# A change to a kernel

A Trainium2 kernel in raw Bass. Each change is traced through the code before it is run; then its result is given, and at the end why.

## The inputs

From the reference program:

~~~python
kernel_name = 'mk_cond_seq_d2_seqx_r8_b1f871'
~~~

The reference program's inputs, by name, type and shape:

~~~text
x: float32 [2, 512, 128]
cond_1024: float32 [2, 128]
L0_cond_norm1_w: float32 [128]
L0_cond_film1_w: float32 [128, 256]
L0_cond_film1_b: float32 [256]
L0_cond_q_w: float32 [128, 128]
L0_cond_q_b: float32 [128]
L0_cond_k_w: float32 [128, 128]
L0_cond_k_b: float32 [128]
L0_cond_v_w: float32 [128, 128]
L0_cond_v_b: float32 [128]
L0_cond_proj_w: float32 [128, 128]
L0_cond_proj_b: float32 [128]
L0_cond_norm2_w: float32 [128]
L0_cond_film2_w: float32 [128, 256]
L0_cond_film2_b: float32 [256]
L0_cond_mlp_w1: float32 [128, 512]
L0_cond_mlp_b1: float32 [512]
L0_cond_mlp_w2: float32 [512, 128]
L0_cond_mlp_b2: float32 [128]
L1_cond_W_ada: float32 [128, 128]
L1_cond_b_ada: float32 [128]
L1_cond_ln1_g: float32 [128]
L1_cond_ln1_b: float32 [128]
L1_cond_Wqkv: float32 [3072, 128]
L1_cond_qn_g: float32 [64]
L1_cond_qn_b: float32 [64]
L1_cond_kn_g: float32 [64]
L1_cond_kn_b: float32 [64]
L1_cond_Wout: float32 [128, 1024]
L1_cond_mlp_g: float32 [128]
L1_cond_mlp_b: float32 [128]
L1_cond_Wgate: float32 [8, 128]
L1_cond_fc1s: float32 [8, 512, 128]
L1_cond_b1s: float32 [8, 512]
L1_cond_fc2s: float32 [8, 128, 512]
L1_cond_b2s: float32 [8, 128]
~~~

## The kernel

This version passes the check below. Parts that the changes do not touch are left out, as marked.

~~~python
from contextlib import ExitStack
import concourse.bass as bass
from concourse import mybir
P = 128
F32 = mybir.dt.float32
F32R = mybir.dt.float32r
BF16 = mybir.dt.bfloat16
I32 = mybir.dt.int32
ALU = mybir.AluOpType
ACT = mybir.ActivationFunctionType
AX = mybir.AxisListType.X
BYTES = {F32: 4, F32R: 4, BF16: 2, I32: 4}
# ... lines 13 to 19 left out
def wait(eng, semaphore, value):
    if isinstance(value, int) and value <= 0:
        return
    eng.wait_ge(semaphore, value)
def spread(ap, shape):
    return ap.unsqueeze(len(shape) - 1).to_broadcast(shape)
def film_attention_then_expert_choice(
# ... lines 27 to 30 left out
    B, N, D = x.shape
    TOK = B * N
    TC = TOK // P
    NC = N // P
    HD = qn_g.shape[0]
    H = Wqkv.shape[0] // 3 // HD
    WC = Wqkv.shape[0] // P
    KC = H * HD // P
    HID = mlp_w1.shape[1]
    HC = HID // P
    E, DD, _ = fc1s.shape
    CAP = TOK // E
# ... lines 43 to 49 stand in the diff
    CANDS = (1 << DIGIT) - 1
    DIGITS = BITS // DIGIT
    NOWHERE = 255.0
    assert D == P and CAP == P and B == 2 and NC == 4 and HD == 64 and HC == DC == 4 and E == 8
    ctx = ExitStack()
    with ctx:
# ... lines 56 to 65 left out
        def sem(name):
            return ctx.enter_context(nc.semaphore(name))
        pair0 = ctx.enter_context(nc.psum_tensor("pair0", [P, 2, 512], F32))
        bank = [pair0[:, 0, :], pair0[:, 1, :]]
        bank += [ctx.enter_context(nc.psum_tensor(f"bank{i}", [P, 512], F32)) for i in range(2, 4)]
        pair4 = ctx.enter_context(nc.psum_tensor("pair4", [P, 2, 512], F32))
        bank += [pair4[:, 0, :], pair4[:, 1, :]]
        pair = ctx.enter_context(nc.psum_tensor("pair", [P, 2, 512], F32))
        bank += [pair[:, 0, :], pair[:, 1, :]]
        keep = Area((nc.sbuf_base + 31) // 32 * 32)
        ident = keep("ident", [P, P])
        ones_bf = keep("ones_bf", [P, P], BF16)
        before_bf = keep("before_bf", [P, P], BF16)
        iota_row = keep("iota_row", [P, P])
# ... lines 80 to 85 stand in the diff
        cols = keep("cols", [P, NROWS])
        affine = keep("affine", [P, 3, 2, B])
        silu = keep("silu", [P, 3, B])
        x_att = keep("x_att", [P, TC, D])
        wout_T = keep("wout_T", [P, KC, D])
        wgate_T = keep("wgate_T", [P, E])
        table_call = keep("table_call", [P, 2])
        centre = keep("centre", [P, TC])
        sumsq = keep("sumsq", [P, TC])
        meansq = keep("meansq", [P, TC])
        rstd = keep("rstd", [P, TC])
# ... lines 97 to 137 left out
        loop = Area(max(early.at, experts.at))
        w_start = loop.at
        w_hi = loop("w_hi", [P, H, 2 * HD + D], F32R)
        w_lo = loop("w_lo", [P, H, 2 * HD + D], F32R)
        loop2_start = loop.at
        qk_sq = loop("qk_sq", [P, NC, 2, HD])
        qk_ss = loop("qk_ss", [P, NC, 2])
        qk_ms = loop("qk_ms", [P, NC, 2])
# ... lines 146 to 161 stand in the diff
        onehot_T = moe("onehot_T", [P, E, TOK], F32R)
        tn = moe2("tn", [P, TC, D])
        tn_hi = moe2("tn_hi", [P, TC, D], F32R)
        tn_lo = moe2("tn_lo", [P, TC, D], F32R)
# ... lines 166 to 194 left out
        early_in, late_in, film1_in, film2_in, wada_in, x_loaded, qkv_in, bcast_in, mlp_in, wqkv_in, wout_in, fc_in = (
            sem(n) for n in ("early_in", "late_in", "film1_in", "film2_in", "wada_in", "x_loaded", "qkv_in", "bcast_in", "mlp_in",
                             "wqkv_in", "wout_in", "fc_in"))
        proj_in = sem("proj_in")
        consts = sem("consts")
        act_step, dve_step, pool_step = sem("act_step"), sem("dve_step"), sem("pool_step")
        cols_T, cols_ready, cond_exp, silu_ready, film1_done, ada_done, affine_ready = (
            sem(n) for n in ("cols_T", "cols_ready", "cond_exp", "silu_ready", "film1_done",
                             "ada_done", "affine_ready"))
        norm_in, norm_sq, norm_ss, norm_rstd, norm_done, norm_T, h_act, h_dve, h_split = (
            sem(n) for n in ("norm_in", "norm_sq", "norm_ss", "norm_rstd", "norm_done", "norm_T",
                             "h_act", "h_dve", "h_split"))
        xpb_ready, xmb_ready = sem("xpb_ready"), sem("xmb_ready")
        qkv0_done, q0_ready, k0_ready, v0_ready = (
            sem(n) for n in ("qkv0_done", "q0_ready", "k0_ready", "v0_ready"))
        s0_done, max0_done, exp0_done, p0_ready, pT0_done, pT0_copied, o0_done, o0_copied, proj0_done, mid_ready = (
            sem(n) for n in ("s0_done", "max0_done", "exp0_done", "p0_ready", "pT0_done", "pT0_copied",
                             "o0_done", "o0_copied", "proj0_done", "mid_ready"))
        u0_done, gelu0_done, y0_done = sem("u0_done"), sem("gelu0_done"), sem("y0_done")
        wT_done, wT_copied, w_split = (sem(n) for n in ("wT_done", "wT_copied", "w_split"))
        centring_ready, centre_ready = sem("centring_ready"), sem("centre_ready")
        qkv_done, sq_done, ss_done, rstd_done, normed, v_taken, v_placed = (
            sem(n) for n in ("qkv_done", "sq_done", "ss_done", "rstd_done", "normed", "v_taken", "v_placed"))
        kqT_done, kq_affine, highs_done, lows_done, q_hi_moved, split_done, o_normed = (
            sem(n) for n in ("kqT_done", "kq_affine", "highs_done", "lows_done", "q_hi_moved", "split_done",
# ... lines 220 to 227 stand in the diff
        tn_means, tn_ss, tn_scale, tn_done, tn_high, tn_diff, tn_split = (
            sem(n) for n in ("tn_means", "tn_ss", "tn_scale", "tn_done", "tn_high", "tn_diff", "tn_split"))
        digit_step, cmp_done, count_done = sem("digit_step"), sem("cmp_done"), sem("count_done")
        masks_ready, ranks_done, taken_ready, slots_done, slots_ready, hots_done, gate_split = (
            sem(n) for n in ("masks_ready", "ranks_done", "taken_ready", "slots_done", "slots_ready",
                             "hots_done", "gate_split"))
        fcT_done, fcT_copied = sem("fcT_done"), sem("fcT_copied")
        xg_done, xg_ready, wslot_done, wslot_ready, hotT_done, hotT_copied = (
            sem(n) for n in ("xg_done", "xg_ready", "wslot_done", "wslot_ready", "hotT_done",
                             "hotT_copied"))
        w_rows_done, w_rows_copied = sem("w_rows_done"), sem("w_rows_copied")
        sum_copied, sumT_done = sem("sum_copied"), sem("sumT_done")
        fc1_done, gelu_done, fc2_done, y_ready, sum_done, final_ready, stored = (
            sem(n) for n in ("fc1_done", "gelu_done", "fc2_done", "y_ready", "sum_done", "final_ready",
                             "stored"))
        def banks_of(p):
            return {1: pair0, 3: pair4}.get(p, pair) if isinstance(p, int) else pair
        def in_banks(p):
# ... lines 246 to 272 stand in the diff
        def weight_bank(n):
            return bank[7] if n < QK_BANKS + WOUT_BANKS else bank[5 + n % 2]
        def weight_part(t, n):
            if n < QK_BANKS:
                kind, h0 = (1, 0)[n * 4 // KC], n * 8 % H
                return t[:, h0:h0 + 8, kind * HD:kind * HD + HD]
            m = n - QK_BANKS - WOUT_BANKS
            h0 = m // 2 * 8
            return t[:, h0:h0 + 8, 2 * HD:2 * HD + D].rearrange("p (k t) d -> p t k d", t=2)[:, m % 2, :, :]
        def weight_psum(n):
            return weight_bank(n)[:, :].rearrange("p (h d) -> p h d", d=HD if n < QK_BANKS else D)
# ... lines 284 to 301 left out
        def _(sp):
# ... lines 303 to 319 left out
            sp.wait_ge(qkv_done, 1)
# ... lines 321 to 324 left out
            sp.dma_start(b2_all[:, :, :], b2s.unsqueeze(0).to_broadcast([P, E, D])).then_inc(fc_in, 16)
            for half in range(2):
                sp.wait_ge(final_ready, half + 1)
                sp.dma_start(out[half].rearrange("(c p) d -> p c d", p=P),
                             final[:, half * NC:half * NC + NC, :]).then_inc(stored, 16)
            sp.wait_ge(stored, 32)
        @block.gpsimd
        def _(pool):
            steps = [0]
            def link(ins):
                steps[0] += 1
                ins.then_inc(pool_step, 1)
                pool.wait_ge(pool_step, steps[0])
            link(pool.memset(ident[:, :], 0.0))
            pool.affine_select(out=ident[:, :], in_=ident[:, :], compare_op=ALU.not_equal, fill=1.0, base=0,
                               pattern=[[-1, P]], channel_multiplier=1).then_inc(consts, 1)
            pool.memset(minus_half[:, :], -0.5).then_inc(consts, 1)
            link(pool.memset(ones_bf[:, :], 1.0))
# ... lines 343 to 345 left out
                      allow_small_or_imprecise_dtypes=True).then_inc(consts, 1)
            pool.wait_ge(consts, 4)
            link(pool.memset(centring[:, :], 0.0))
            link(pool.memset(centring[0:HD, 0:HD], -1.0 / HD))
# ... lines 350 to 357 stand in the diff
                link(pool.tensor_scalar(meansq[:, at], sumsq[:, at], 1.0 / D, eps, ALU.mult, ALU.add))
                pool.tensor_tensor(rstd[:, at], meansq[:, at], minus_half[:, at], ALU.pow).then_inc(norm_rstd, 1)
            norm_scale(0, 0, EPS0)
            norm_scale(0, 1, EPS0)
            pool.wait_ge(x_loaded, 16)
            pool.wait_ge(bcast_in, 48)
# ... lines 364 to 369 stand in the diff
                at = slice(b * NC, b * NC + NC)
                pool.wait_ge(norm_done, 3 + b)
                pool.tensor_tensor(x_mid[:, at, :], x_mid[:, at, :],
                                   mb0[:, :].unsqueeze(1).to_broadcast([P, NC, D]), ALU.add).then_inc(xmb_ready, 1)
            norm_scale(2, 0, EPS1)
            def piece_scale(p, lows_before):
                wait(pool, ss_done, p + 1)
                wait(pool, normed, p)
                wait(pool, lows_done, 2 * lows_before)
# ... lines 379 to 400 stand in the diff
            pool.wait_ge(centre_ready, 1)
            pool.tensor_tensor(xn[:, at, :], x_att[:, at, :], spread(centre[:, at], [P, NC, D]), ALU.add)\
# ... lines 403 to 412 stand in the diff
            pool.tensor_tensor(shift[:, :], centre[:, :], rstd[:, :], ALU.mult).then_inc(tn_scale, 1)
        @block.scalar
        def _(act):
# ... lines 416 to 424 left out
            act.activation(silu[:, 0, :], cols[:, 0:B], ACT.Exp, scale=-1.0).then_inc(cond_exp, 1)
            def into_h(k):
# ... lines 427 to 429 left out
                act.activation(h_T[:, 0:N], bank[1][:, :], ACT.Identity, bias=affine[:, k, 1, 0:1],
                               scale=affine[:, k, 0, 0:1]).then_inc(h_act, 1)
# ... lines 432 to 436 left out
            def turned0(g):
                act.wait_ge(pT0_done, g + 1)
                wait(act, o0_done, g - 1)
                act.activation(pT0[:, g % 2, :, :].rearrange("p c n -> p (c n)"), bank[3 + g % 2][:, :],
                               ACT.Copy).then_inc(pT0_copied, 1)
            def copy_weights(n):
                act.wait_ge(wT_done, n + 1)
                if n < QK_BANKS or n >= QK_BANKS + WOUT_BANKS:
                    act.activation(weight_part(w_hi, n), weight_psum(n), ACT.Copy).then_inc(wT_copied, 1)
                else:
                    m = n - QK_BANKS
                    act.activation(wout_T[:, 4 * m:4 * m + 4, :].rearrange("p c d -> p (c d)"),
                                   weight_bank(n)[:, :], ACT.Copy).then_inc(wT_copied, 1)
            for g in range(TC):
                act.wait_ge(max0_done, g + 1)
                wait(act, pT0_done, g - 1)
                act.activation(p0[:, g % 2, :], bank[1 + g % 2][:, :], ACT.Exp, bias=soft0[:, g, 0:1],
                               accum_out=soft0[:, g, 1:2]).then_inc(exp0_done, 1)
# ... lines 455 to 469 left out
            def gelu0(n):
                b, c = n // HC, n % HC
                act.wait_ge(u0_done, n + 1)
                act.activation(u0[:, c, b * N:b * N + N], bank[3 + n % 2][:, :], ACT.Gelu,
                               bias=col("mlp_b1", c)).then_inc(gelu0_done, 1)
# ... lines 475 to 479 left out
            act.activation(wgate_T[:, :], bank[6][:, 0:E], ACT.Copy).then_inc(wT_copied, 1)
# ... lines 481 to 484 left out
            act.wait_ge(norm_T, 5)
            for half in range(2):
                act.activation(h_T[:, half * (N // 2):(half + 1) * (N // 2)],
# ... lines 488 to 579 stand in the diff
                    act.activation(tn_sq[:, t, :], x_att[:, t, :], ACT.Identity, scale=-1.0 / D,
                                   accum_out=centre[:, t:t + 1]).then_inc(tn_means, 1)
                if b == 0:
                    act.wait_ge(xaT_done, 1)
                    act.activation(xa_T[:, 0:N], bank[6], ACT.Copy).then_inc(xaT_act, 1)
            act.wait_ge(logits_sub, 1)
            act.activation(gate_x[:, :, :], gate_x[:, :, :], ACT.Exp).then_inc(gate_exp, 1)
            act.activation(table_call[:, 1:2], minus_half[:, 0:1], ACT.Gelu_apprx_tanh)
            act.wait_ge(tn_means, TC)
            for t in range(TC):
                act.activation(tn_sq[:, t, :], x_att[:, t, :], ACT.Square, bias=centre[:, t:t + 1],
                               accum_out=sumsq[:, t:t + 1]).then_inc(tn_ss, 1)
            def copy_experts(n):
                act.wait_ge(fcT_done, n + 1)
                dst = fc1_T[:, n, :] if n < E else fc2_T[:, n - E, :, :].rearrange("p c d -> p (c d)")
                act.activation(dst, bank[1 + n % 4][:, :], ACT.Copy).then_inc(fcT_copied, 1)
# ... lines 596 to 601 left out
            for half in range(2):
                at = slice(half * NC, half * NC + NC)
                act.wait_ge(tn_done, NC * (half + 1))
                act.activation(tn_hi[:, at, :], tn[:, at, :], ACT.Copy).then_inc(tn_high, 1)
# ... lines 606 to 635 left out
            act.activation(sum_T[:, 0:N], bank[7], ACT.Copy).then_inc(sum_copied, 1)
        @block.vector
        def _(dve):
            steps = [0]
            def link(ins):
                steps[0] += 1
                ins.then_inc(dve_step, 1)
                dve.wait_ge(dve_step, steps[0])
            def sum_squares(k, b):
                dve.wait_ge(norm_sq, 2 * k + b + 1)
                at = slice(b * NC, b * NC + NC)
                dve.tensor_reduce(sumsq[:, at], sq0[:, at, :], AX, ALU.add).then_inc(norm_ss, 1)
# ... lines 648 to 652 left out
            def into_h(k):
                dve.wait_ge(norm_T, 2 * k + 2)
                dve.tensor_scalar(h_T[:, N:TOK], bank[2][:, :], affine[:, k, 0, 1:2], affine[:, k, 1, 1:2],
                                  ALU.mult, ALU.add).then_inc(h_dve, 1)
# ... lines 657 to 663 left out
            dve.tensor_tensor(silu[:, 2, :], silu[:, 1, :], cols[:, 0:B], ALU.mult).then_inc(silu_ready, 1)
# ... lines 665 to 689 left out
            for b in range(B):
                dve.wait_ge(qkv0_done, 3 * b + 1)
                dve.tensor_scalar(qT0[:, b * N:b * N + N], bank[3 + b][:, :], col("q_b"), float(D) ** -0.5,
                                  ALU.add, ALU.mult).then_inc(q0_ready, 1)
                dve.wait_ge(qkv0_done, 3 * b + 3)
                dve.tensor_tensor(v0[:, b * NC:b * NC + NC, :],
                                  bank[(7, 0)[b]][:, :].rearrange("p (c d) -> p c d", d=D),
                                  vb0[:, :].unsqueeze(1).to_broadcast([P, NC, D]), ALU.add).then_inc(v0_ready, 1)
            def attended0(b):
                dve.wait_ge(o0_done, NC * (b + 1))
                dve.tensor_copy(oT0[:, b * N:b * N + N], bank[5 + b][:, :]).then_inc(o0_copied, 1)
            def batch_out0(b):
                dve.wait_ge(proj0_done, b + 1)
                dve.wait_ge(xpb_ready, 1)
# ... lines 704 to 761 left out
            for half in range(2):
                dve.wait_ge(h_act, 3 + half)
                split_h(half * (N // 2), (half + 1) * (N // 2))
            def piece_ss(p):
                wait(dve, sq_done, p + 1)
                dve.tensor_reduce(qk_ss[:, :, :], qk_sq[:, :, :, :], AX, ALU.add).then_inc(sq_summed, 1)
                wait(dve, sq_summed, p + 1)
                wait(dve, rstd_done, p)
                dve.tensor_scalar(qk_ms[:, :, :], qk_ss[:, :, :], 1.0 / HD, EPS1, ALU.mult, ALU.add)\
                   .then_inc(ss_done, 1)
            def piece_norm(p, p_in):
                wait(dve, rstd_done, p + 1)
                wait(dve, v_taken, p + 1)
                wait(dve, kqT_done, p - 1)
                dve.tensor_tensor(qk_n[:, p_in % 2, :, :, :],
                                  in_banks(p)[:, :, 0:2 * HD].rearrange("p c (t d) -> p c t d", d=HD),
# ... lines 778 to 791 stand in the diff
                   .then_inc(split_done, 1)
            def lows_here(p):
                for lo, dst in ((HD, q_s), (0, k_low)):
# ... lines 795 to 836 stand in the diff
            piece_norm(0, 0)
            block_out(1)
            dve.tensor_scalar(centre[:, NC:TC], centre[:, NC:TC], 1.0 / D, None, ALU.mult).then_inc(centre_ready, 1)
            piece_norm(1, 1)
            piece_high(0, 0)
            lows_here(0)
            sum_squares(2, 1)
            piece_high(1, 1)
            scaled(2, 1, xn)
            lows_here(1)
            for half in range(2):
                dve.wait_ge(h_act, 5 + half)
                split_h(N + half * (N // 2), N + (half + 1) * (N // 2))
            piece_ss(2)
# ... lines 851 to 862 stand in the diff
                dve.memset(cand[:, c, :], start).then_inc(digit_step, 1)
            dve.memset(thr[:, :], 0).then_inc(digit_step, 1)
            dve.wait_ge(xaT_done, 2)
            dve.tensor_copy(xa_T[:, N:TOK], bank[6]).then_inc(xaT_dve, 1)
            logits = bank[7][:, 0:TC * E].rearrange("p (c e) -> p c e", e=E)
            dve.wait_ge(logits_done, 1)
            link(dve.tensor_reduce(gate_m[:, 0, :], logits, AX, ALU.max))
# ... lines 870 to 878 left out
            def settle(n, slot):
# ... lines 880 to 887 left out
                dve.tensor_scalar(next_offset[:, :, :], offset[:, slot, :, :], 1.0 / (1 << DIGIT), None,
                                  ALU.mult).then_inc(digit_step, 1)
                dve.tensor_scalar(offset[:, 1 - slot, :, :], offset[:, slot, :, :], 1.0 / (1 << DIGIT), None,
                                  ALU.mult).then_inc(digit_step, 1)
# ... lines 892 to 896 left out
                dve.scalar_tensor_tensor(out=hit[:, :, :], in0=counts, scalar=CAP - 0.5,
                                         in1=offset[:, slot, 0:1, :].to_broadcast([P, CANDS, E]),
                                         op0=ALU.is_ge, op1=ALU.mult).then_inc(digit_step, 1)
# ... lines 900 to 924 left out
            dve.tensor_tensor(taken[:, :, :], rank[:, :, :], above[:, :, :], ALU.add).then_inc(taken_ready, 1)
# ... lines 926 to 932 left out
            dve.tensor_scalar(slot_of[:, :, :], slot_of[:, :, :], NOWHERE, None, ALU.add).then_inc(slots_ready, 1)
# ... lines 934 to 940 left out
            def join_weights(q):
                at = 256 + E * E // 2 * q
                dve.wait_ge(wslot_done, q + 1)
                dve.tensor_reduce(w_slot[:, E // 2 * q:E // 2 * (q + 1)],
                                  bank[0][:, at:at + E // 2 * (E + 2)].rearrange("p (e k) -> p e k", k=E + 2)[:, :, 0:2],
                                  AX, ALU.add).then_inc(wslot_ready, 1)
# ... lines 947 to 968 left out
        def _(pe):
            def turn4(dst, srcs):
                for n, s in enumerate(srcs):
                    last = pe.transpose(dst[:, n * P:n * P + P], s, ident[:, :])
                return last
# ... lines 974 to 1122 left out
            pe.transpose(bank[6][:, 0:E], wgate[:, :], ident[0:E, 0:E]).then_inc(wT_done, 1)
# ... lines 1124 to 1130 left out
            def project(p, p_in, head):
                if not (isinstance(p, int) and p in (1, 3)):
                    wait(pe, normed, p)
                    wait(pe, v_taken, p)
                for c in range(2):
                    at = (p_in // 2 % 2 * NC + p_in % 2 * 2 + c) * P
                    for n, (h_part, w_part) in enumerate(((h_hi, w_hi), (h_hi, w_lo), (h_lo, w_hi))):
                        last = pe.matmul(banks_of(p)[:, c, :], h_part[:, at:at + P],
                                         w_part[:, bass.ds(head, 2), :].rearrange("p h w -> p (h w)"),
                                         start=(n == 0), stop=(n == 2))
                last.then_inc(qkv_done, 1)
# ... lines 1142 to 1197 stand in the diff
            keep_busy(6)
            turn_norm(2, 1)
# ... lines 1200 to 1218 stand in the diff
                    pe.wait_ge(xaT_act, 1)
                turn4(bank[6], [x_att[:, b * NC + c, :] for c in range(NC)]).then_inc(xaT_done, 1)
            def logits(b):
                pe.wait_ge((xaT_act, xaT_dve)[b], 1)
# ... lines 1223 to 1231 left out
            def turn_experts(n):
# ... lines 1233 to 1235 left out
                turn4(bank[1 + n % 4], src).then_inc(fcT_done, 1)
# ... lines 1237 to 1375 left out
~~~

## The check

Each version is built for the chip and then run in the instruction-level simulator with its race detector on. The run must end, and the outputs must be finite and agree with the reference within bounds. A version can fail by a data race, a semaphore race, a deadlock, NaN or inf, wrong values, a read of memory that it has not written, or a refusal by the build. The simulator fills memory that was never written with NaN and refuses most reads of bytes that still belong to an earlier tile.

## Change 1, to the kernel above

~~~diff
--- before.py
+++ after.py
@@ -43,7 +43,9 @@
     DC = DD // P
     UNITS = H * B
     PER = 4
-    STEPS = UNITS // PER
+    PAIRS = 3
+    RUN = 2 * PAIRS * B
+    assert UNITS % RUN == 2 * PER
     EPS0, EPS1 = 1e-6, 1e-5
     BITS = 30
     DIGIT = 3
@@ -80,6 +82,7 @@
         minus_half = keep("minus_half", [P, TC])
         centring = keep("centring", [P, P])
         minus_ident = keep("minus_ident", [P, P], F32R)
+        ident_r = keep("ident_r", [P, P], F32R)
         shift = keep("shift", [P, TC])
         early_rows = keep("early_rows", [EARLY, P])
         late_rows = keep("late_rows", [NROWS - EARLY, P])
@@ -146,16 +149,17 @@
         qk_rstd = loop("qk_rstd", [P, NC, 2])
         qk_n = loop("qk_n", [P, 2, NC, 2, HD])
         v_new = loop("v_new", [P, 2, NC, D])
-        v_s = loop("v_s", [P, PER, NC, D])
+        v_s = loop("v_s", [P, 2 * PAIRS, NC, D + 1])
         kq32 = loop("kq32", [P, 2, N // 2])
-        q_s = loop("q_s", [P, 2, 2, N], F32R)
-        k_s = loop("k_s", [P, 2, 2, N], F32R)
-        k_low = loop("k_low", [P, 2, 2, N], F32R)
-        negmax = loop("negmax", [P, 4])
-        probs = loop("probs", [P, 2, N])
-        probs_T = loop("probs_T", [P, 2, NC, P])
-        row_sum = loop("row_sum", [P, 2, NC])
+        kq_second = loop("kq_second", [P, 2, N // 2])
+        q_s = loop("q_s", [P, PAIRS, 2, N], F32R)
+        k_s = loop("k_s", [P, PAIRS, 2, N], F32R)
+        k_low = loop("k_low", [P, PAIRS, 2, N], F32R)
+        q_shift = loop("q_shift", [P, PAIRS, 2, N], F32R)
+        negmax = loop("negmax", [P, NC], F32R)
+        probs_T = loop("probs_T", [P, 2, N])
         o_rec = loop("o_rec", [P, NC])
+        assert loop.at <= nc.sbuf_top
         moe = Area(loop2_start)
         moe2 = Area(w_start)
         onehot = moe("onehot", [P, TC, E, CAP], F32R)
@@ -220,8 +224,10 @@
                              "o_normed"))
         o_rec_done = sem("o_rec_done")
         sq_summed = sem("sq_summed")
-        scores_done, max_done, exp_done, probsT_done, probs_copied, pv_done = (
-            sem(n) for n in ("scores_done", "max_done", "exp_done", "probsT_done", "probs_copied", "pv_done"))
+        s_done, max_done, shift_done, shift_copied, st_done, exp_done, pv_done, q_beside = (
+            sem(n) for n in ("s_done", "max_done", "shift_done", "shift_copied", "st_done", "exp_done", "pv_done",
+                             "q_beside"))
+        tiles_ready = sem("tiles_ready")
         xaT_done, xaT_act, xaT_dve, logits_done, logits_sub, gate_exp, gate_ready = (
             sem(n) for n in ("xaT_done", "xaT_act", "xaT_dve", "logits_done", "logits_sub", "gate_exp",
                              "gate_ready"))
@@ -246,27 +252,25 @@
             return banks_of(p)[:, :, :].rearrange("p a (c w) -> p (a c) w", c=2)
         def piece_at(t, p_in, lo=0, hi=P):
             half = p_in % 2 * (N // 2)
-            return t[lo:hi, p_in // 2 % 2, :, half:half + N // 2]
+            return t[lo:hi, p_in // 2 % PAIRS, :, half:half + N // 2]
         def kq_from(p):
-            return probs[:, 0, :].rearrange("p (h n) -> p h n", h=2) if isinstance(p, int) and p == 1 else kq32[:, :, :]
-        def group_unused(p, p_in):
-            return 4 * (p - 2) if p_in % 2 == 0 else 4 * (p - 3)
-        OPENING = dict(turn={(0, 3): 2, (1, 0): 3, (2, 0): 4, (3, 0): 5},
-                       project={(0, 3): 4, (1, 3): 5, (2, 3): 6, (3, 3): 7},
-                       enter={(1, 0): 4, (2, 0): 5, (3, 0): 6},
-                       affine={(1, 0): 2, (1, 1): 3, (2, 1): 4, (3, 1): 5},
-                       place={(0, 3): 2, (1, 3): 3, (2, 3): 4, (3, 3): 5},
-                       total={(1, 0): 4, (2, 0): 5, (3, 0): 6},
-                       norm={(0, 1): 3, (1, 2): 4, (2, 2): 5, (3, 2): 6},
-                       high={(1, 0): 2, (1, 1): 3, (2, 1): 4, (3, 1): 5},
-                       low={(1, 2): 2, (1, 3): 3, (2, 3): 4, (3, 3): 5})
-        def due(step, opening, u, j, c, chunk, ahead):
-            if opening:
-                p = OPENING[step].get((j, c))
-                return () if p is None else ((p, p),)
-            return ((u + ahead, j + ahead),) if c == chunk else ()
+            return kq_second[:, :, :] if isinstance(p, int) and p == 1 else kq32[:, :, :]
+        def turn_bank(p):
+            return bank[3] if isinstance(p, int) and p < 2 else bank[1]
+        def pair_free(p, p_in):
+            return 4 * (p - 4) if p_in % 2 == 0 else 4 * (p - 5)
+        def due(u, lo, hi):
+            return not isinstance(u, int) or lo <= u <= hi
+        def every_time(eng, time):
+            for u in range(PER):
+                time(u, u, 0)
+            with eng.Fori(0, UNITS // RUN) as m:
+                for r in range(PER, PER + RUN):
+                    time(m * RUN + r, r, m * (RUN // PER) + r // PER)
+            for u in range(UNITS - PER, UNITS + 2):
+                time(u, u, u // PER)
         def attended(b):
-            return UNITS - (B - 1 - b) * PER // B
+            return 2 * (UNITS - (B - 1 - b) * PER // B)
         QK_BANKS, WOUT_BANKS, V_BANKS = 2 * KC // 4, KC // 4, H // 4
         W_BANKS = QK_BANKS + WOUT_BANKS + V_BANKS
         SPLITS = QK_BANKS + V_BANKS
@@ -350,8 +354,8 @@
             link(pool.memset(centring[HD:P, HD:P], -1.0 / HD))
             pool.tensor_tensor(centring[:, :], centring[:, :], ident[:, :], ALU.add).then_inc(centring_ready, 1)
             pool.wait_ge(centring_ready, 1)
-            link(pool.memset(k_low[HD:P, :, :, :].bitcast(F32), 0.0))
             link(pool.tensor_scalar(minus_ident[:, :], ident[:, :], -1.0, None, ALU.mult))
+            link(pool.tensor_copy(ident_r[:, :], ident[:, :]))
             def norm_scale(k, b, eps):
                 pool.wait_ge(norm_ss, 2 * k + b + 1)
                 at = slice(b * NC, b * NC + NC)
@@ -364,6 +368,11 @@
             pool.wait_ge(norm_done, 2)
             bias = lambda t: t[:, :].unsqueeze(1).to_broadcast([P, TC, D])
             pool.tensor_tensor(x_in[:, :, :], x_in[:, :, :], bias(pb0), ALU.add).then_inc(xpb_ready, 1)
+            pool.wait_ge(xpb_ready, 1)
+            link(pool.memset(k_low[HD:P, :, :, :].bitcast(F32), 0.0))
+            link(pool.memset(k_low[HD:HD + 1, :, :, :].bitcast(F32), 1.0))
+            link(pool.memset(q_shift[HD:P, :, :, :].bitcast(F32), 0.0))
+            pool.memset(v_s[:, :, :, D:D + 1], 1.0).then_inc(tiles_ready, 1)
             norm_scale(1, 0, EPS0)
             norm_scale(1, 1, EPS0)
             for b in range(B):
@@ -379,22 +388,20 @@
                 pool.tensor_tensor(qk_rstd[:, :, :].rearrange("p c t -> p (c t)"),
                                    qk_ms[:, :, :].rearrange("p c t -> p (c t)"),
                                    minus_half[:, 0:2 * NC], ALU.pow).then_inc(rstd_done, 1)
-            def piece_low(p, p_in, scales_before):
+            def piece_low(p, p_in):
                 wait(pool, highs_done, p + 1)
-                wait(pool, rstd_done, scales_before)
-                wait(pool, scores_done, group_unused(p, p_in))
+                wait(pool, rstd_done, p + 1)
+                wait(pool, st_done, pair_free(p, p_in))
                 for lo, dst in ((HD, q_s), (0, k_low)):
                     hi = lo + HD
                     pool.tensor_tensor(piece_at(dst, p_in, lo, hi), kq32[lo:hi, :, :],
                                        piece_at(k_s, p_in, lo, hi).bitcast(F32), ALU.subtract)\
                         .then_inc(lows_done, 1)
-            def body(i, last=False):
-                for j in range(PER):
-                    u = i * PER + j
-                    if not (last and j >= PER - 3):
-                        piece_scale(u + 3, u + 2)
-                    if not (last and j >= PER - 2):
-                        piece_low(u + 2, j + 2, UNITS if last else u + 4)
+            def time(u, r, i):
+                if due(u, 0, UNITS - 3):
+                    piece_low(u + 2, r + 2)
+                if due(u, 0, UNITS - 4):
+                    piece_scale(u + 3, u + 3)
             piece_scale(0, 0)
             piece_scale(1, 0)
             at = slice(NC, TC)
@@ -403,10 +410,7 @@
                 .then_inc(norm_in, 1)
             norm_scale(2, 1, EPS1)
             piece_scale(2, 2)
-            body(0)
-            with pool.Fori(1, STEPS - 1) as i:
-                body(i)
-            body(STEPS - 1, last=True)
+            every_time(pool, time)
             pool.wait_ge(tn_ss, TC)
             link(pool.tensor_scalar(meansq[:, :], sumsq[:, :], 1.0 / D, EPS1, ALU.mult, ALU.add))
             link(pool.tensor_tensor(rstd[:, :], meansq[:, :], minus_half[:, :], ALU.pow))
@@ -488,92 +492,98 @@
                                bank[1][:, half * (N // 2):(half + 1) * (N // 2)], ACT.Identity,
                                bias=affine[:, 2, 1, 0:1], scale=affine[:, 2, 0, 0:1]).then_inc(h_act, 1)
             act.activation(table_call[:, 0:1], minus_half[:, 0:1], ACT.Exp)
-            def piece_in(p, p_in):
+            def piece_square(p):
                 wait(act, qkv_done, p + 1)
                 wait(act, sq_summed, p)
-                qkv = in_banks(p)
-                act.activation(qk_sq[:, :, :, :].rearrange("p c t d -> p c (t d)"), qkv[:, :, 0:2 * HD],
+                act.activation(qk_sq[:, :, :, :].rearrange("p c t d -> p c (t d)"), in_banks(p)[:, :, 0:2 * HD],
                                ACT.Square).then_inc(sq_done, 1)
+            def piece_v(p, p_in):
+                wait(act, qkv_done, p + 1)
                 wait(act, v_placed, p - 1)
-                act.activation(v_new[:, p_in % 2, :, :], qkv[:, :, 2 * HD:2 * HD + D], ACT.Copy)\
+                act.activation(v_new[:, p_in % 2, :, :], in_banks(p)[:, :, 2 * HD:2 * HD + D], ACT.Copy)\
                    .then_inc(v_taken, 1)
             def piece_place(p, p_in):
                 wait(act, v_taken, p + 1)
-                wait(act, pv_done, 4 * p - 8)
-                heads, chunks = p_in // 2 % 2 * 2, p_in % 2 * 2
-                act.activation(v_s[:, heads:heads + 2, chunks:chunks + 2, :],
+                wait(act, pv_done, pair_free(p, p_in))
+                heads, chunks = p_in // 2 % PAIRS * 2, p_in % 2 * 2
+                act.activation(v_s[:, heads:heads + 2, chunks:chunks + 2, 0:D],
                                v_new[:, p_in % 2, :, :].rearrange("p (c h) d -> p h c d", h=2), ACT.Copy)\
                    .then_inc(v_placed, 1)
             def piece_affine(p):
                 wait(act, kqT_done, p + 1)
                 if not (isinstance(p, int) and p == 1):
                     wait(act, lows_done, 2 * p)
-                act.activation(kq_from(p).rearrange("p h n -> p (h n)"), bank[5][:, :], ACT.Identity,
+                act.activation(kq_from(p).rearrange("p h n -> p (h n)"), turn_bank(p)[:, :], ACT.Identity,
                                bias=col("kq_b"), scale=col("kq_g")).then_inc(kq_affine, 1)
-            def q_high(p):
-                act.wait_ge(highs_done, p + 1)
-                act.activation(piece_at(q_s, p, 0, HD), piece_at(k_s, p, HD, P).bitcast(F32), ACT.Copy)\
+            def q_high(p, p_in):
+                wait(act, highs_done, p + 1)
+                act.activation(piece_at(q_s, p_in, 0, HD), piece_at(k_s, p_in, HD, P).bitcast(F32), ACT.Copy)\
                    .then_inc(q_hi_moved, 1)
-            def k_low_beside(p):
+            def q_high_beside(p, p_in):
+                wait(act, q_hi_moved, p + 1)
+                wait(act, st_done, pair_free(p, p_in))
+                act.activation(piece_at(q_shift, p_in, 0, HD), piece_at(q_s, p_in, 0, HD).bitcast(F32), ACT.Copy)\
+                   .then_inc(q_beside, 1)
+            def k_high_beside(p):
                 act.wait_ge(lows_done, 2 * p + 2)
                 act.wait_ge(q_hi_moved, p + 1)
                 act.activation(piece_at(k_s, p, HD, P), piece_at(k_s, p, 0, HD).bitcast(F32), ACT.Copy)\
                    .then_inc(split_done, 1)
-            def chunk_exp(g, u, c, j):
-                wait(act, max_done, g + 1)
-                if c == 0:
-                    wait(act, o_rec_done, u - 1)
-                wait(act, probsT_done, g - 1)
-                act.activation(probs[:, c % 2, :], bank[c % 2][:, :], ACT.Exp, bias=negmax[:, c:c + 1],
-                               accum_out=row_sum[:, j % 2, c:c + 1]).then_inc(exp_done, 1)
-            def copy_probs(g, c):
-                wait(act, probsT_done, g + 1)
-                wait(act, pv_done, g - 1)
-                act.activation(probs_T[:, c % 2, :, :].rearrange("p c n -> p (c n)"), bank[2 + c % 2][:, :],
-                               ACT.Copy).then_inc(probs_copied, 1)
-            def body(i, first=False, last=False):
-                for j in range(PER):
-                    u = i * PER + j
-                    start = first and j == 0
-                    for c in range(NC):
-                        g = u * NC + c
-                        if not (last and j >= PER - 3):
-                            for p, p_in in due("enter", first, u, j, c, 0, 3):
-                                piece_in(p, p_in)
-                        if not (last and j >= PER - 2):
-                            for p, _ in due("affine", first, u, j, c, 1, 2):
-                                piece_affine(p)
-                        if not (start and c < 2):
-                            copy_probs(g - 2, c)
-                        chunk_exp(g, u, c, j)
-                        if not (last and j >= PER - 2):
-                            for p, p_in in due("place", first, u, j, c, 3, 2):
-                                piece_place(p, p_in)
-            piece_in(0, 0)
-            piece_in(1, 1)
+            def keys_exp(u, k):
+                wait(act, st_done, 4 * u + k + 1)
+                wait(act, pv_done, 4 * u + k - 1)
+                act.activation(probs_T[:, k % 2, :], bank[2 + k % 2][:, :], ACT.Exp).then_inc(exp_done, 1)
+            def copy_shift(u, r):
+                wait(act, shift_done, u + 1)
+                act.activation(q_shift[HD:HD + 1, r // 2 % PAIRS, r % 2, :], bank[1][HD:HD + 1, :], ACT.Copy)\
+                   .then_inc(shift_copied, 1)
+            def time(u, r, i):
+                if due(u, 1, UNITS - 4):
+                    piece_square(u + 3)
+                if due(u, 0, UNITS - 3):
+                    piece_affine(u + 2)
+                if due(u, 1, UNITS - 4):
+                    piece_v(u + 3, r + 3)
+                if due(u, 1, UNITS):
+                    keys_exp(u - 1, 0)
+                    keys_exp(u - 1, 1)
+                if due(u, 0, UNITS - 3):
+                    q_high(u + 2, r + 2)
+                if due(u, 1, UNITS):
+                    keys_exp(u - 1, 2)
+                if due(u, 0, UNITS - 3):
+                    piece_place(u + 2, r + 2)
+                    q_high_beside(u + 2, r + 2)
+                if due(u, 1, UNITS):
+                    keys_exp(u - 1, 3)
+                if due(u, 0, UNITS - 1):
+                    copy_shift(u, r)
+            act.wait_ge(tiles_ready, 1)
+            piece_square(0)
+            piece_v(0, 0)
+            piece_square(1)
+            piece_v(1, 1)
             piece_place(0, 0)
             piece_place(1, 1)
             piece_affine(0)
-            q_high(0)
+            q_high(0, 0)
             piece_affine(1)
             act.wait_ge(norm_in, 2)
             square(xn, 1)
-            k_low_beside(0)
-            q_high(1)
+            k_high_beside(0)
+            q_high(1, 1)
             act.wait_ge(norm_T, 6)
             for half in range(2):
                 at = half * (N // 2)
                 act.activation(h_T[:, N + at:N + at + N // 2], bank[2][:, at:at + N // 2], ACT.Identity,
                                bias=affine[:, 2, 1, 1:2], scale=affine[:, 2, 0, 1:2]).then_inc(h_act, 1)
-            k_low_beside(1)
-            piece_in(2, 2)
-            piece_in(3, 3)
-            body(0, first=True)
-            with act.Fori(1, STEPS - 1) as i:
-                body(i)
-            body(STEPS - 1, last=True)
-            copy_probs(UNITS * NC - 2, 0)
-            copy_probs(UNITS * NC - 1, 1)
+            k_high_beside(1)
+            for p in (2, 3):
+                piece_square(p)
+                piece_v(p, p)
+            q_high_beside(0, 0)
+            q_high_beside(1, 1)
+            every_time(act, time)
             for b in range(B):
                 act.wait_ge(o_normed, attended(b))
                 for t in range(b * NC, b * NC + NC):
@@ -778,14 +788,9 @@
                                   spread(qk_rstd[:, :, :], [P, NC, 2, HD]), ALU.mult).then_inc(normed, 1)
             def piece_high(p, p_in):
                 wait(dve, kq_affine, p + 1)
-                wait(dve, scores_done, group_unused(p, p_in))
+                wait(dve, st_done, pair_free(p, p_in))
                 dve.tensor_copy(piece_at(k_s, p_in), kq_from(p)).then_inc(highs_done, 1)
-                wait(dve, highs_done, p + 1)
-                if isinstance(p, int) and p < 2:
-                    return
-                dve.tensor_copy(piece_at(q_s, p_in, 0, HD), piece_at(k_s, p_in, HD, P).bitcast(F32))\
-                   .then_inc(q_hi_moved, 1)
-            def piece_low(p, p_in):
+            def k_high_beside(p, p_in):
                 wait(dve, lows_done, 2 * p + 2)
                 wait(dve, q_hi_moved, p + 1)
                 dve.tensor_copy(piece_at(k_s, p_in, HD, P), piece_at(k_s, p_in, 0, HD).bitcast(F32))\
@@ -795,42 +800,41 @@
                     hi = lo + HD
                     dve.tensor_tensor(piece_at(dst, p, lo, hi), kq_from(p)[lo:hi, :, :],
                                       piece_at(k_s, p, lo, hi).bitcast(F32), ALU.subtract).then_inc(lows_done, 1)
-            def chunk_max(g, s):
-                wait(dve, scores_done, g + 1)
-                dve.tensor_reduce(negmax[:, s:s + 1], bank[s % 2][:, :], AX, ALU.max, negate=True)\
-                   .then_inc(max_done, 1)
-            def unit_out(u, slot, b):
-                o = bank[4][:, :].rearrange("p (c d) -> p c d", d=D)
+            def row_max(u, c):
+                wait(dve, s_done, 4 * u + c + 1)
+                if c == 0:
+                    wait(dve, shift_done, u)
+                dve.tensor_reduce(negmax[:, c:c + 1], bank[0][:, :], AX, ALU.max, negate=True).then_inc(max_done, 1)
+            def unit_out(u, r):
+                sums = pair4[:, :, 0:2 * (D + 1)].rearrange("p b (t w) -> p b t w", w=D + 1)[:, :, :, D:D + 1]
                 wait(dve, pv_done, 4 * u + 4)
-                dve.reciprocal(o_rec[:, :], row_sum[:, slot, :]).then_inc(o_rec_done, 1)
+                dve.reciprocal(o_rec[:, :].rearrange("p (b t w) -> p b t w", b=2, w=1), sums).then_inc(o_rec_done, 1)
                 wait(dve, o_rec_done, u + 1)
-                wait(dve, o_normed, u)
+                wait(dve, o_normed, 2 * u)
                 for c in range(NC):
-                    at = x_att[:, b * NC + c, :]
-                    last = dve.scalar_tensor_tensor(out=at, in0=o[:, c, :], scalar=o_rec[:, c:c + 1], in1=at,
-                                                    op0=ALU.mult, op1=ALU.add)
-                last.then_inc(o_normed, 1)
-            def body(i, first=False, last=False):
-                for j in range(PER):
-                    u = i * PER + j
-                    start = first and j == 0
-                    for c in range(NC):
-                        g = u * NC + c
-                        if c == 3 and not start:
-                            unit_out(u - 1, (j + 1) % 2, (j + 3) // 2 % 2)
-                        chunk_max(g, c)
-                        if not (last and j >= PER - 2):
-                            for p, p_in in due("high", first, u, j, c, 1, 2):
-                                piece_high(p, p_in)
-                        if not (last and j >= PER - 3):
-                            for p, _ in due("total", first, u, j, c, 0, 3):
-                                piece_ss(p)
-                        if not (last and j >= PER - 3):
-                            for p, p_in in due("norm", first, u, j, c, 2, 3):
-                                piece_norm(p, p_in)
-                        if not (last and j >= PER - 2):
-                            for p, p_in in due("low", first, u, j, c, 3, 2):
-                                piece_low(p, p_in)
+                    at = x_att[:, r // 2 % B * NC + c, :]
+                    last = dve.scalar_tensor_tensor(out=at, in0=pair4[:, c // 2, c % 2 * (D + 1):c % 2 * (D + 1) + D],
+                                                    scalar=o_rec[:, c:c + 1], in1=at, op0=ALU.mult, op1=ALU.add)
+                    if c % 2:
+                        last.then_inc(o_normed, 1)
+            def time(u, r, i):
+                if due(u, 0, UNITS - 1):
+                    row_max(u, 0)
+                if due(u, 0, UNITS - 3):
+                    piece_high(u + 2, r + 2)
+                if due(u, 2, UNITS + 1):
+                    unit_out(u - 2, r - 2)
+                if due(u, 0, UNITS - 1):
+                    row_max(u, 1)
+                if due(u, 1, UNITS - 4):
+                    piece_ss(u + 3)
+                if due(u, 0, UNITS - 1):
+                    row_max(u, 2)
+                    row_max(u, 3)
+                if due(u, 0, UNITS - 3):
+                    k_high_beside(u + 2, r + 2)
+                if due(u, 0, UNITS - 4):
+                    piece_norm(u + 3, r + 3)
             piece_ss(0)
             dve.wait_ge(ss_done, 1)
             piece_ss(1)
@@ -851,12 +855,8 @@
             dve.wait_ge(ss_done, 3)
             piece_ss(3)
             piece_norm(2, 2)
-            body(0, first=True)
-            with dve.Fori(1, STEPS - 1) as i:
-                body(i)
-            body(STEPS - 1, last=True)
-            unit_out(UNITS - 1, 1, B - 1)
-            dve.wait_ge(o_normed, UNITS)
+            every_time(dve, time)
+            dve.wait_ge(o_normed, 2 * UNITS)
             for c in range(CANDS):
                 start = (c + 1) << (BITS - DIGIT)
                 dve.memset(offset[:, 0, c, :], float(start)).then_inc(digit_step, 1)
@@ -1142,56 +1142,80 @@
             def turn_piece(p, p_in):
                 wait(pe, normed, p + 1)
                 wait(pe, kq_affine, p)
-                turn4(bank[5], [qk_n[:, p_in % 2, 2 * c + h, :, :].rearrange("p t d -> p (t d)")
-                                for h in range(2) for c in range(2)]).then_inc(kqT_done, 1)
-            def scores(g, u, c, j):
+                wait(pe, shift_copied, p - 2)
+                turn4(turn_bank(p), [qk_n[:, p_in % 2, 2 * c + h, :, :].rearrange("p t d -> p (t d)")
+                                     for h in range(2) for c in range(2)]).then_inc(kqT_done, 1)
+            def scores(u, r, c):
                 if c == 0:
-                    wait(pe, split_done, u + 2 - j % 2)
-                wait(pe, exp_done, g - 1)
-                at, slot, h = slice(c * P, c * P + P), j // 2, j % 2
-                pe.matmul(bank[c % 2][:, :], q_s[:, slot, h, at], k_s[:, slot, h, :], start=True, stop=False)
-                pe.matmul(bank[c % 2][:, :], q_s[:, slot, h, at], k_low[:, slot, h, :],
-                          start=False, stop=True).then_inc(scores_done, 1)
-            def turn_probs(g, c):
-                wait(pe, exp_done, g + 1)
-                wait(pe, probs_copied, g - 1)
-                turn4(bank[2 + c % 2], [probs[:, c % 2, k * P:k * P + P] for k in range(NC)])\
-                    .then_inc(probsT_done, 1)
-            def mix(g, u, c, slot):
-                wait(pe, probs_copied, g + 1)
-                if c == 0:
-                    wait(pe, v_placed, u + 2 - slot % 2)
-                    wait(pe, o_normed, u)
-                for k in range(NC):
-                    last = pe.matmul(bank[4][:, c * D:c * D + D], probs_T[:, c % 2, k, :],
-                                     v_s[:, slot, k, :], start=(k == 0), stop=(k == NC - 1))
+                    wait(pe, split_done, u + 2 - r % 2)
+                wait(pe, max_done, 4 * u + c)
+                pair_at, h = r // 2 % PAIRS, r % 2
+                pe.matmul(bank[0][:, :], q_s[:, pair_at, h, c * P:c * P + P], k_s[:, pair_at, h, :],
+                          start=True, stop=True).then_inc(s_done, 1)
+            def shifts(u, r):
+                wait(pe, max_done, 4 * u + 4)
+                wait(pe, kq_affine, (u + 3) if due(u, 0, UNITS - 3) else UNITS)
+                for c in range(NC):
+                    last = pe.matmul(bank[1][:, c * P:c * P + P], negmax[:, c:c + 1].to_broadcast([P, P]),
+                                     ident_r[:, :], start=True, stop=True)
+                last.then_inc(shift_done, 1)
+            def scores_T(u, r, k):
+                pair_at, h, at = r // 2 % PAIRS, r % 2, slice(k * P, k * P + P)
+                wait(pe, exp_done, 4 * u + k - 1)
+                pe.matmul(bank[2 + k % 2][:, :], k_s[:, pair_at, h, at], q_s[:, pair_at, h, :], start=True, stop=False)
+                if k == 0:
+                    wait(pe, q_beside, u + 2 - r % 2)
+                    wait(pe, shift_copied, u + 1)
+                pe.matmul(bank[2 + k % 2][:, :], k_low[:, pair_at, h, at], q_shift[:, pair_at, h, :],
+                          start=False, stop=True).then_inc(st_done, 1)
+            def mix(u, r, k):
+                wait(pe, exp_done, 4 * u + k + 1)
+                if k == 0:
+                    wait(pe, v_placed, u + 2 - r % 2)
+                for c in range(NC):
+                    if k == 0 and c % 2 == 0:
+                        wait(pe, o_normed, 2 * u - 1 + c // 2)
+                    last = pe.matmul(pair4[:, c // 2, c % 2 * (D + 1):(c % 2 + 1) * (D + 1)],
+                                     probs_T[:, k % 2, c * P:c * P + P], v_s[:, r % (2 * PAIRS), k, :],
+                                     start=(k == 0 and c % 2 == 0), stop=(k == NC - 1 and c % 2 == 1),
+                                     skip_group_check=True)
                 last.then_inc(pv_done, 1)
-            def body(i, first=False, last=False):
-                for j in range(PER):
-                    u = i * PER + j
-                    for c in range(NC):
-                        g = u * NC + c
-                        scores(g, u, c, j)
-                        if first and j == 0 and c == 3:
-                            pe.wait_ge(normed, 4)
-                        if not (last and j >= PER - 2):
-                            for p, p_in in due("turn", first, u, j, c, 0, 2):
-                                turn_piece(p, p_in)
-                        if not (first and j == 0 and c < 2):
-                            turn_probs(g - 2, c % 2)
-                        if not last:
-                            for p, p_in in due("project", first, u, j, c, 3, 4):
-                                project(p, p_in, p // PER * 2 if first else 2 * i + 2)
-                        if not (first and j == 0 and c < 3):
-                            back = u if c == 3 else u - 1
-                            mix(g - 3, back, (c + 1) % NC, j if c == 3 else (j - 1) % PER)
+            def time(u, r, i):
+                live, back = due(u, 0, UNITS - 1), due(u, 1, UNITS)
+                if due(u, 0, UNITS - 3):
+                    turn_piece(u + 2, r + 2)
+                if live:
+                    scores(u, r, 0)
+                if due(u, 2, UNITS + 1):
+                    mix(u - 2, r - 2, 3)
+                if back:
+                    scores_T(u - 1, r - 1, 0)
+                    scores_T(u - 1, r - 1, 1)
+                if live:
+                    scores(u, r, 1)
+                if back:
+                    mix(u - 1, r - 1, 0)
+                    scores_T(u - 1, r - 1, 2)
+                    mix(u - 1, r - 1, 1)
+                if live:
+                    scores(u, r, 2)
+                if back:
+                    scores_T(u - 1, r - 1, 3)
+                if live:
+                    scores(u, r, 3)
+                if due(u, 0, UNITS - 5):
+                    project(u + 4, r + 4, 2 * i + 2)
+                if live:
+                    shifts(u, r)
+                if back:
+                    mix(u - 1, r - 1, 2)
             project(0, 0, 0)
             pe.wait_ge(h_split, 2)
             project(1, 1, 0)
             down0(1, range(NC // 2, NC))
             def keep_busy(times):
                 for _ in range(times):
-                    turn4(bank[3], [ident[:, :]] * 4)
+                    turn4(bank[5], [ident[:, :]] * 4)
             turn_piece(0, 0)
             keep_busy(3)
             turn_piece(1, 1)
@@ -1200,19 +1224,10 @@
             keep_busy(2)
             pe.wait_ge(h_split, 3)
             project(2, 2, 0)
-            pe.wait_ge(kq_affine, 2)
             pe.wait_ge(h_split, 4)
             project(3, 3, 0)
-            body(0, first=True)
-            with pe.Fori(1, STEPS - 1) as i:
-                body(i)
-            body(STEPS - 1, last=True)
-            G = UNITS * NC
-            turn_probs(G - 2, 0)
-            mix(G - 3, UNITS - 1, 1, PER - 1)
-            turn_probs(G - 1, 1)
-            mix(G - 2, UNITS - 1, 2, PER - 1)
-            mix(G - 1, UNITS - 1, 3, PER - 1)
+            pe.wait_ge(tiles_ready, 1)
+            every_time(pe, time)
             def turn_tokens(b):
                 pe.wait_ge(o_normed, attended(b))
                 if b:
~~~

### Trace

1. Hunks in order.
   - Constants: `STEPS` becomes `PAIRS = 3`, `RUN = 12`, with an assert.
   - `ident_r` is added.
   - Loop buffers: `v_s` becomes [P,6,NC,129]; `kq_second` and `q_shift` are new; `q_s`, `k_s` and `k_low` get three slots; `negmax` becomes F32R; `probs` and `row_sum` go.
   - New semaphores; helpers `turn_bank`, `pair_free`, `due`, `every_time`, `attended`.
   - Pool: memsets moved, `tiles_ready` added, `piece_low` and `time` rewritten.
   - ACT: `piece_in` is split; `q_high`, `q_high_beside`, `keys_exp` and `copy_shift` are used.
   - DVE: `row_max`, and `unit_out` over `pair4`.
   - PE: scores in bank 0, turns and shifts in bank 1, transposed scores in banks 2 and 3, mix in banks 4 and 5; `keep_busy` moves to bank 5; one `kq_affine` wait is removed.

2. Trip arithmetic. UNITS = 8 mod 12, so take 32: the opening is u=0..3, the loop runs m=0,1 with r=4..15 giving u=4..27, and the tail is 28..33. The residues used are mod 2, 4 and 6, and all divide 12. The tail's r=28 agrees with r=4 mod 12. `project(u + 4, r + 4, 2 * i + 2)` needs i=u//4: the loop gives 3m+r//4, and the tail passes u//4. In the loop u stays at or below 27, where every `due` holds (`UNITS-5`=27). The indices are sound.

3. Slot reuse. Piece p fills pair p//2%3, which units p-6 and p-5 held for even p. `pair_free` gives 4*(p-4) for even p, 4*(p-5) for odd p. For p=6 that is 8, units 0 and 1 exactly; p=7 also gives 8. `piece_high`, `piece_low` and `q_high_beside` wait on `st_done`, and `piece_place` on `pv_done`. `q_high` has no such wait, but it waits on `highs_done`, incremented after `piece_high` has waited. The row-max scores also read `q_s` and `k_s`; they precede that unit's `scores_T` on PE, and the Trainium skill's TensorE page states that matmuls complete in program order.

4. First writes. Rows 64.. of `k_low` are zeroed, then row 64 set to 1.0, each through `link`; `q_shift[HD:P]` likewise; the `v_s` ones column increments `tiles_ready`. PE and ACT both wait for `tiles_ready`. `copy_shift` fills row 64 of the slot before `scores_T` passes `wait(pe, shift_copied, u + 1)`. `q_shift[0:HD]` is covered by `q_beside`. `ident_r` is written under `link`, before everything later on Pool. Whether the hidden areas overlap the moved memset targets cannot be seen; `loop` starts after `early.at` and `experts.at`.

5. Bank 1 carries two uses. `turn_piece(u+2)` waits `kq_affine` u+2 and `shift_copied` u; `shifts(u)` waits `kq_affine` u+3; `copy_shift(u)` follows. At u=30 no turn separates `shifts(29)` from `shifts(30)`: is the copy of 29 awaited? `scores_T(29, …, 0)` earlier in time(30) waits `shift_copied` 30. The same holds for 31. The first turn there, piece 2, overwrites `pair0` of `project(1)`: `normed` 3 implies `piece_norm(2)`, which follows `piece_norm(1)` and required `v_taken` 3. So both readers are finished.

6. Banks 3 and 5 swap roles in the opening. `turn_piece(0)` now takes bank 3, where the older code's `keep_busy(3)` wrote just behind the same turn on PE; `keep_busy` takes bank 5, which the old turn wrote there. The removed `kq_affine` 2 wait guarded bank 5 against `project(3)`; `piece_affine` reads bank 3 now, so it guards nothing there. Bank 3's next writer, `scores_T(0,1)`, follows `turn_piece(2)`, which waits `kq_affine` 2.

7. Banks 0, 2, 3. `scores(u,c)` waits `max_done` 4u+c, so each read is finished. `scores_T` index g waits `exp_done` g-1, meaning g-2 has been exponentiated, the right parity. `keys_exp` g waits `pv_done` g-1, so `probs_T` slot g-2 is free. `negmax` is rewritten only after `shift_done` u.

8. Banks 4 and 5. Each bank gets two 129-column groups, 258 floats. Could the second group lose its partial sum? Only c=0 and c=2 at k=0 have `start`; c=1 and c=3 then meet clear bits and overwrite, and later k accumulate. The PSUM page describes exactly this idiom: `first_mm` on the first group only, disjoint columns. Across units, c=0 waits `o_normed` 2u-1 and c=2 waits 2u, matching one increment per bank. `project(3)` used these banks; `turn_piece(3)`, waiting `normed` 4, precedes `mix(0)`, and `piece_norm(3)` waits `v_taken` 4.

9. `o_rec`: the reciprocal is issued before `wait(dve, o_normed, 2 * u)`. Does it overwrite scalars still in use? `pv_done` 4u+4 already implies that mix passed `o_normed` 2u, so the earlier readers are done. Its output view [P,2,2,1] matches the strided sums. `attended(0)` = 2*30 covers units up to 29, the last of batch 0.

10. Values. `k_s·q_s + k_low·q_shift` is k_hi·q_hi + k_hi·q_lo + k_lo·q_hi plus 1·(-max). `shifts` multiplies a broadcast column by identity, so every output partition holds `negmax[j,c]` at column c*128+j, and partition 64 is copied. Rounding of the shift is common to numerator and ones-column sum, so it cancels. The max omits k_lo, which only shifts the exponent slightly. `v_s` slot r%6 equals pair*2+head.

11. Deadlock, trip u=1. PE: turn 3 needs `normed` 4, from DVE time(0), where `piece_norm(3)` needs Pool's `piece_scale(3)`, after `piece_low(2)`, after `highs_done` 3, after `kq_affine` 3 and `row_max(0,0)`; all come from PE/ACT time(0) without needing time(1). `project(4)` in time(0) needs `normed` 4, and `row_max(0,3)` precedes that, fed by scores issued before the project. Middle trip: `keys_exp(u-1,1)` needs `mix(u-2,3)`, early in PE time(u), whose `exp_done` came in ACT time(u-1). `mix(u-1,2)` after `shifts(u)` needs `keys_exp(u-1,2)`, behind `q_high`, fed by `piece_high`; DVE is not behind that mix. Tail: u=32 and 33 run only the trailing mixes and outputs. No cycle appears.

12. Semaphore sharing. `split_done` has two ACT increments, then DVE ones. DVE's first waits `q_hi_moved` 3, which ACT issues in time(0), after both `k_high_beside` calls in a strict FIFO queue. `lows_done` moves from DVE to Pool behind `highs_done` 3. `q_hi_moved` is now ACT alone.

13. Legality and space. `copy_shift` starts at partition 64 on both sides; `unit_out` takes one PSUM tensor input. The step-0 F32R stationary operand is unusual; the Trainium skill does not say it is refused. Growth is near 27 KiB; the total cannot be formed, and an assert guards it.

14. No fault follows from the printed lines. The riskiest access is `shifts` into bank 1, closed by `kq_affine` u+3 before it and `shift_copied` after it. Remaining doubts are space and hidden overlap. The forecast is a pass.

Verdict before the run: it passes the check (chance of passing: 79 in 100).

### Result

The version failed with a data race.

~~~text
RaceCondition: Single-core race (core 0)
READ(k_s_119) without proper synchronization with prior op WRITE(k_s_119) which is DVE instruction #88, but this READ is only synchronized with DVE instructions through #85.
Prior Instruction I-1801 : DVE TensorCopy wait:S[kq_affine]>=1 out=[dt.float32r@k_s_119_set:[[3072, 128], [512, 2], [1, 256]]] in=[dt.float32@kq32_116_set:[[512, 128], [1, 512]]]  update:S[highs_done]++1
Current Instruction I-1802 : DVE TensorTensor out=[dt.float32r@q_s_118_set+196608:[[3072, 64], [512, 2], [1, 256]]] in=[dt.float32@kq32_116_set+32768:[[512, 64], [1, 512]], dt.float32@k_s_119_set+196608:[[3072, 64], [512, 2], [1, 256]]] op=AluOpType.subtract  update:S[lows_done]++1
~~~

## Trying a fix

The current instruction is the DVE subtraction of `lows_here(0)`: it writes `q_s` and reads `k_s[HD:P]`. The prior one is the DVE `tensor_copy` of `piece_high(0, 0)`, which fills `k_s` and increments `highs_done`. DVE is known to be synchronized only through #85, while that copy is #88. Nothing printed between the two calls waits. The old `piece_high` issued `wait(dve, highs_done, p + 1)` after the copy, ahead of its early return for `p < 2`; the change deleted it along with the `q_s` copy that moved to ACT. Program order on DVE does not make the read safe. `lows_here` needs that wait for p = 0 and p = 1. In the loop, ACT and Pool wait on `highs_done`, and DVE's `k_high_beside` waits on both of them, so a wait inside `lows_here` alone suffices.

~~~diff
--- before.py
+++ after.py
@@ -797,4 +797,5 @@
                    .then_inc(split_done, 1)
             def lows_here(p):
+                wait(dve, highs_done, p + 1)
                 for lo, dst in ((HD, q_s), (0, k_low)):
                     hi = lo + HD
~~~

`highs_done` reaches 1 with the copy of piece 0 and 2 with that of piece 1, so each `lows_here` starts after its own `k_s` write has landed. Both copies precede their waits on DVE, so no cycle or shared-count race arises, and no space is added. The failed run reached the simulator, so the build and the space assert held. The remaining risk is a later fault among left-out lines or in the rewritten loop that this race hid. Chance of passing: 80 in 100.

The patched version passed the check.

The run confirms the missing wait in `lows_here`, and the check passes; the patched version was not run on a chip. The patch cures the fault: both subtractions of each opening piece now follow the completed copy into `k_s`. It restores an order that the old `piece_high` had, and gives up no part of the change. The one line covers both pieces; no run tested piece 1 alone, and the body of `scaled`, called between `piece_high(1, 1)` and `lows_here(1)`, is left out, so the need for the wait at piece 1 is not shown. No other printed place needs mending.

## Why change 1 failed

The rule that decides the case stands in the Trainium skill's VectorE page: the DRAIN after an instruction does not make a same-engine read-after-write safe, and there a copy of the tail of a tile just written read stale columns. What happens on a chip for these shapes was not measured.

Before the change, the wait stood ahead of the `p < 2` return in `piece_high`, so it protected the opening pieces as well.

The trace in hindsight. No step visited the place. Step 1 reduced the DVE hunk to "`row_max`, and `unit_out` over `pair4`", so the removed `wait(dve, highs_done, p + 1)` was never listed, and `lows_here` was never traced as a reader of `k_s`. Step 12 used `highs_done` only for Pool, in "`lows_done` moves from DVE to Pool behind `highs_done` 3". That counts on DVE making the first `lows_done` increments, four of them in `lows_here`, but does not ask what those instructions read.

The printed `piece_high(0, 0)` directly followed by `lows_here(0)`, beside the minus line, showed the gap. Step 14 is false where it says "No fault follows from the printed lines": the removed wait, the call order and the read are all printed, and the forecast of a pass fell with it. Step 11 is false where it says that u=32 and 33 "run only the trailing mixes and outputs": at u=32 `back` still holds, so PE also issues the four `scores_T` of unit 31 and ACT its four `keys_exp`. That slip had no part in the failure.

To carry over. When a helper loses a semaphore wait on its own engine's write, follow every later reader of that buffer on the same engine, including callers outside the loop; on VectorE queue order does not order a read after a write.
